# A change to a kernel

A Trainium2 kernel in raw Bass. Each change is traced through the code before it is run; then its result is given, and at the end why.

## The inputs

From the reference program:

~~~python
kernel_name = 'mk_conv_attn_hybrid_d2_conv_nchw256_r2_8e67aa'
~~~

The reference program's inputs, by name, type and shape:

~~~text
x: float32 [2, 128, 32, 32]
L0_conv_gn_weight: float32 [128]
L0_conv_gn_bias: float32 [128]
L0_conv_qkv_weight: float32 [384, 128]
L0_conv_out_weight: float32 [128, 128]
L0_conv_out_bias: float32 [128]
L1_attn_Wk: float32 [128, 128]
L1_attn_bk: float32 [128]
L1_attn_Wq: float32 [128, 128]
L1_attn_bq: float32 [128]
L1_attn_Wv: float32 [128, 128]
L1_attn_bv: float32 [128]
L1_attn_Wr: float32 [128, 128]
L1_attn_br: float32 [128]
L1_ffn_Wr: float32 [128, 8]
L1_ffn_br: float32 [8]
L1_ffn_ln_g: float32 [8, 128]
L1_ffn_ln_b: float32 [8, 128]
L1_ffn_W1: float32 [8, 128, 512]
L1_ffn_b1: float32 [8, 512]
L1_ffn_W2: float32 [8, 512, 128]
L1_ffn_b2: float32 [8, 128]
~~~

## The kernel

This version passes the check below. Parts that the changes do not touch are left out, as marked.

~~~python
import concourse.bass as bass
from concourse import mybir
from contextlib import ExitStack
from math import sqrt
def build_program(nc, x, gn_weight, gn_bias, qkv_weight, out_weight, out_bias, Wk, bk, Wq, bq, Wv, bv, Wr, br,
                  router_w, router_b, ln_g, ln_b, W1, b1, W2, b2, out):
    f32, f32r = mybir.dt.float32, mybir.dt.float32r
    i32, u32 = mybir.dt.int32, mybir.dt.uint32
    ALU, ACT, AX = mybir.AluOpType, mybir.ActivationFunctionType, mybir.AxisListType.X
    B, C, H_, W_ = x.shape
    L = H_ * W_
    P = 128
    J = L // P
    HALF = 512
    HEADS0, HD = 4, 32
    PAIRS = HEADS0 // 2
    UNITS = B * PAIRS
    QT, KT = L // P, L // P
    STEPS = 2 * KT
    SCORE_SCALE = 1.0 / sqrt(C)
    HEADS1, HK = 8, 16
    E, D, HID = W1.shape
    HC = HID // P
    TILES = (2 * L + E * (P - 1)) // P
    NT = B * TILES
# ... lines 26 to 31 stand in the diff
    EPS = 1e-5
    GROUPS = J // 2
    SPLIT = 3 * HD
    STACK = SPLIT + 2
    QH = QT // 2
    RING = 2 * QH + 1
    PLAIN_FIRST = RING - 1
    SLOTS = 2 * UNITS * RING
    xs = nc.dram_tensor("expert_in", (NT * P, RW), f32).ap()
    yt = nc.dram_tensor("token_out", (2 * B * L + 2 * TILES * P, D), f32).ap()
    ctx = ExitStack()
    with ctx:
# ... lines 44 to 47 left out
        def at(name, shape, dt, offset):
            size = 4
            for n in shape[1:]:
                size *= n
            return nc.alloc_sbuf_tensor_at(name, list(shape), dt, offset=start + offset), (offset + size + 31) // 32 * 32
        def sb(name, shape, dt=f32):
            t, end = at(name, shape, dt, room[0])
            room[0] = (end + 31) // 32 * 32
            return t
        def sem(name):
            return ctx.enter_context(nc.semaphore(name))
# ... lines 59 to 70 left out
        ones = sb("ones", [P, P])
# ... lines 72 to 78 left out
        above, _ = at("above", [P, 2, HALF], f32, room[0])
        X = sb("X", [P, B, L])
        kd_hi, kd_lo = ([at(f"{name}{b}", [P, HALF], f32r, room[0] + 4 * (L * b + HALF * i))[0] for b in range(B)]
                        for i, name in enumerate(("kd_hi", "kd_lo")))
        xn = sb("xn", [P, B, L])
        zeros, _ = at("zeros", [P, TILES, RW], f32, room[0])
        t2 = sb("t2", [P, B, J, P])
        X2 = sb("X2", [P, B, J, RW])
        kd = [at(f"kd{b}", [P, HALF], f32, room[0] - 4 * HALF * (b + 1))[0] for b in range(B)]
        Kd, o = at("Kd", [P, B, HEADS0, HALF], f32r, w2_at)
        assert o <= w2_at + 4 * E * HC * D
        XP = sb("XP", [P, B, J, P])
        probs = sb("probs", [P, 3, 2 * HALF])
        vT = sb("vT", [P, B, KT, C])
        attn = sb("attn", [P, B, L])
        wrow = attn[:, 0, :].rearrange("p (j c) -> p j c", j=8)
        gn_row, vrow = attn[0:2, 1, 0:P], attn[0:3 + 2 * E + E * HC, 1, P:2 * P]
        hl_at = room[0]
        q_hi, q_lo, k_hi, k_lo = ([sb(name, [P, L], f32r), at(name + "1", [P, L], f32r, 4 * L * i)[0]]
                                  for i, name in enumerate(("q_hi", "q_lo", "k_hi", "k_lo")))
        stack_at = room[0]
        Qs = sb("Qs", [P, B, HEADS0, L], f32r)
        Ks = sb("Ks", [P, B, HEADS0, L], f32r)
        QV, o = at("QV", [P, J, 2, P], f32, hl_at)
# ... lines 103 to 108 stand in the diff
                            for i in range(3))
        hot = xn[:, 0, 4 * P:4 * P + 2 * E * J].rearrange("p (w e j) -> p w e j", w=2, e=E)
        cmp = xn[:, 0, 5 * P:5 * P + TILES * E].rearrange("p (t e) -> p t e", e=E)
        XR, o = at("XR", [P, NBX, RW], f32, stack_at)
        XTT, o = at("XTT", [P, NB, P], f32, o)
        H1, o = at("H1", [P, NB, HID], f32, o)
        GT, o = at("GT", [P, 2, HC, P], f32, o)
        Y, o = at("Y", [P, NBY, D], f32, o)
        YG, o = at("YG", [P, B, 2 * J, D], f32, o)
        OUT, o = at("OUT", [P, B, L], f32, o)
        gates, o = at("gates", [P, B, 2 * J, P], f32, o)
        assert o <= stack_at + 2 * B * HEADS0 * L * 4
        gst = sb("gst", [P, B, 2, 6])
        gmv = sb("gmv", [P, B, 2])
        gtmp = sb("gtmp", [P, B, 4])
        ve = sb("ve", [P, 2 + 3 * B, J])
        rstd = sb("rstd", [P, 2 + 3 * B, J])
        lst = sb("lst", [P, J, 6])
        lmv = sb("lmv", [P, J, 2])
        pm = sb("pm", [P, 2, 2, QH])
# ... lines 129 to 136 stand in the diff
        lg = sb("lg", [P, J, E])
        lst2 = sb("lst2", [P, J, 4])
        top = sb("top", [P, J, 8])
        topi = sb("topi", [P, J, 8], u32)
        topf = sb("topf", [P, J, 2])
        wts = sb("wts", [P, B, J, 2])
        mask = sb("mask", [P, E, J])
        cnt_i = sb("cnt_i", [P, E], i32)
        cnt = sb("cnt", [P, 3, E])
# ... lines 146 to 151 left out
        assert start + room[0] <= nc.sbuf_usable_end
        ps = ctx.enter_context(nc.psum_tensor("ps", [P, 8 * HALF], f32))
        def bank(i, n=1):
            return ps[:, i * HALF:(i + n) * HALF]
# ... lines 156 to 158 left out
        stack_in = [sem(f"stack_in{u}") for u in range(UNITS)]
        stack_in_pool = sem("stack_in_pool")
        mrow_in = [sem(f"mrow_in{u}_{h}") for u in range(UNITS) for h in range(2)]
# ... lines 162 to 164 left out
        x_in = [sem(f"x_in{i}") for i in range(NBX)]
        y_sent = [sem(f"y_sent{i}") for i in range(NBY)]
        stored = sem("stored")
        dve_chain, pool_chain = sem("dve_chain"), sem("pool_chain")
        ident_ready, consts_ready = sem("ident_ready"), sem("consts_ready")
        wT_ready, wT_sb = sem("wT_ready"), sem("wT_sb")
        vcol_ready, vcol_sb = sem("vcol_ready"), sem("vcol_sb")
        gn_in, gn_out = sem("gn_in"), sem("gn_out")
        var_ready, rstd_ready = sem("var_ready"), sem("rstd_ready")
        xn_ready, resid_ready = sem("xn_ready"), sem("resid_ready")
        qkv_ready, hi_ready, qk_split, v_sb = sem("qkv_ready"), sem("hi_ready"), sem("qk_split"), sem("v_sb")
        kd_in = [sem(f"kd_in{u}") for u in range(UNITS)]
        kb_sb, kd_made, kd_hi_ready, kd_lo_ready = sem("kb_sb"), sem("kd_made"), sem("kd_hi_ready"), sem("kd_lo_ready")
        diff_ready, above_ready = sem("diff_ready"), sem("above_ready")
# ... lines 179 to 184 stand in the diff
        ekT_ready, ekT_sb = sem("ekT_ready"), sem("ekT_sb")
        qsub_ready, qexp_ready, qn_ready = sem("qsub_ready"), sem("qexp_ready"), sem("qn_ready")
        ctx_ready, ct_sb, m1_ready, m1_sb = sem("ctx_ready"), sem("ct_sb"), sem("m1_ready"), sem("m1_sb")
        qT_ready, qT_sb, att_ready, n2_ready = sem("qT_ready"), sem("qT_sb"), sem("att_ready"), sem("n2_ready")
        n2T_ready, n2T_sb, lg_ready = sem("n2T_ready"), sem("n2T_sb"), sem("lg_ready")
        lsub_ready, lexp_ready = sem("lsub_ready"), sem("lexp_ready")
        mask_ready, cum_ready, slots_ready, tab_ready = sem("mask_ready"), sem("cum_ready"), sem("slots_ready"), sem("tab_ready")
        x2_ready = sem("x2_ready")
        xT_ready, xT_sb, h_ready, h_sb = sem("xT_ready"), sem("xT_sb"), sem("h_ready"), sem("h_sb")
# ... lines 194 to 198 left out
        def head(u, hd):
            return 2 * (u % PAIRS) + hd
        SP_LOADS = 2
# ... lines 202 to 204 left out
        order = [(k, i) for k in range(2 * UNITS) for i in range(RING - 1)]
        for k in range(2 * UNITS):
            order.insert(min(RING * (k + 1), len(order)), (k, "rows"))
        assert len(order) == SLOTS
        place = {slot: g for g, slot in enumerate(order)}
        pairs = [g for g, (k, i) in enumerate(order) if i != "rows"]
        folded = pairs[PLAIN_FIRST:]
        nth_folded = {g: n for n, g in enumerate(folded)}
        AHEAD = RING + 4
        def slots_by(s):
            return min(SLOTS, AHEAD + -(-(SLOTS - AHEAD) * s // (2 * STEPS)))
        def new_slots(s):
            return range(slots_by(s), slots_by(s + 1))
        def slot_banks(g):
            return (6, 7) if g < AHEAD and g % 2 else (0, 1)
# ... lines 220 to 226 stand in the diff
                     57: "gates_exp", 58: "route choose", 60: "counts norm2"}
        LAYER1_AT_TILE = {"before": "residual project tokens_stats tokens keys keys_exp query_value0 query_value1 "
                                    "keyT queries_exp",
                          0: "queries queries_scaled context", 1: "fold", 2: "queryT queryT_sb", 3: "attend stats",
                          4: "norm", 5: "stats2 tokenT", 6: "tokenT_sb", 7: "logits", 8: "gates_exp",
                          9: "route choose counts norm2"}
        def run_parts(parts, where, step, b):
            for name in where.get(step, "").split():
                for part in parts.get(name, []):
                    part(b)
        def expert_steps(step, layer1):
            for s in range(LAST):
                step(s)
# ... lines 240 to 245 stand in the diff
                    for st, parts in ((Qs, (q_hi[b], q_hi[b], q_lo[b])), (Ks, (k_hi[b], k_lo[b], k_hi[b])))
                    for r, part in enumerate(parts)]
        def kd_loads(u, hd):
            b, n = u // PAIRS, head(u, hd)
            return [(Kd[r * HD:(r + 1) * HD, b, n, :].bitcast(f32), part[n * HD:(n + 1) * HD, :].bitcast(f32))
                    for r, part in enumerate((kd_hi[b], kd_lo[b], kd_hi[b]))]
        block = ctx.enter_context(nc.Block())
        @block.sync
        def _(sp):
            sp.dma_start(X[:, 0, :], x[0].rearrange("c h w -> c (h w)")).then_inc(ld_x[0], 16)
            for i, v in enumerate((gn_weight, gn_bias)):
                sp.dma_start(gn_row[i:i + 1, :], v.rearrange("(a c) -> a c", a=1)).then_inc(ld_gn, 16)
            sp.dma_start(X[:, 1, :], x[1].rearrange("c h w -> c (h w)")).then_inc(ld_x[1], 16)
            for i, v in enumerate((out_bias, bk, br)):
                sp.dma_start(vrow[i:i + 1, :], v.rearrange("(a c) -> a c", a=1)).then_inc(ld_vec, 16)
            for i, v in enumerate((ln_g, ln_b)):
# ... lines 262 to 264 left out
            sp.dma_start(bqv[:, 0, :], bq.rearrange("(a c) -> a c", a=1).broadcast_to([P, P])).then_inc(ld_rows, 16)
            sp.dma_start(bqv[:, 1, :], bv.rearrange("(a c) -> a c", a=1).broadcast_to([P, P])).then_inc(ld_rows, 16)
            sp.dma_start(rb[:, :], router_b.rearrange("(a c) -> a c", a=1).broadcast_to([P, E])).then_inc(ld_rows, 16)
            sp.dma_start(rw[:, :], router_w).then_inc(ld_rows, 16)
            sp.wait_ge(consts_ready, 1)
            sp.dma_start(Ks[SPLIT:STACK, :, :, :].bitcast(f32).rearrange("s b n (t q) -> s (b n t) q", q=P),
                         ones[:, :]).then_inc(ones_in, 16)
            def stacks(u):
                b = u // PAIRS
                sp.wait_ge(hi_ready, 2 * b + 2)
                sp.wait_ge(qk_split, 2 * b + 2)
                for hd in range(2):
                    for dst, src in stack_loads(u, hd)[0:SP_LOADS if u == 0 and hd else None]:
                        sp.dma_start(dst, src).then_inc(stack_in[u], 16)
            def max_rows(u, qh):
                b, k = u // PAIRS, 2 * u + qh
                sp.wait_ge(mrow_ready, k + 1)
                for hd in range(2):
                    dst = Qs[SPLIT:STACK, b, head(u, hd), qh * HALF:(qh + 1) * HALF]
                    sp.dma_start(dst.bitcast(f32).rearrange("s (t q) -> s t q", t=QH),
                                 mrow[hd * 2 * QH:(hd + 1) * 2 * QH, :].bitcast(f32)).then_inc(mrow_in[k], 16)
# ... lines 286 to 292 left out
            for u in range(PAIRS, UNITS):
                sp.wait_ge(stack_in[u], 16 * 12)
            sp.dma_start(w1[:, :, :], W1.rearrange("e d h -> d e h")).then_inc(ld_w1, 16)
            sp.dma_start(bias2[:, :, :].rearrange("p e h -> p (e h)"),
                         b2.rearrange("(a e) h -> a (e h)", a=1).broadcast_to([P, E * D])).then_inc(ld_b2, 16)
            for k in range(3, 2 * UNITS):
                max_rows(k // 2, k % 2)
            sp.wait_ge(slot_used, SLOTS)
            for e in range(E):
                sp.dma_start(w2[:, e, :, :], W2[e].rearrange("(c p) d -> p c d", p=P)).then_inc(ld_w2, 16)
            def load_tile(t):
                if t >= NBX:
                    sp.wait_ge(xT_sb, t - NBX + 1)
                sp.dma_start(XR[:, t % NBX, :], xs[t * P:(t + 1) * P, :]).then_inc(x_in[t % NBX], 16)
            def load_sent(b):
                for p in range(NBY):
                    sp.wait_ge(y_sent[p], 16 * len(range(p, (b + 1) * TILES, NBY)))
                for g in range(GROUPS):
                    src = yt[2 * b * L:2 * (b + 1) * L, :].rearrange("(p r) d -> p r d", p=P)[:, 4 * g:4 * g + 4, :]
# ... lines 312 to 323 left out
        def _(pool):
            chain = [0]
            def link(ins):
                chain[0] += 1
                ins.then_inc(pool_chain, 1)
                pool.wait_ge(pool_chain, chain[0])
            def select(t, pattern, base_, mult, op, fill):
                link(nc.gpsimd.affine_select(out=t, in_=t, compare_op=op, fill=fill, base=base_, pattern=pattern,
                                             channel_multiplier=mult))
# ... lines 333 to 341 left out
            nc.gpsimd.memset(ones[:, :], 1.0).then_inc(consts_ready, 1)
            def rsqrt(i):
                n = 1 if i < B else J
                pool.wait_ge(var_ready, i + 1)
                nc.gpsimd.tensor_tensor(rstd[:, i, 0:n], ve[:, i, 0:n], minus_half[:, 0:n], ALU.pow).then_inc(rstd_ready, 1)
            rsqrt(0)
            rsqrt(1)
            pool.wait_ge(hi_ready, 2)
            pool.wait_ge(qk_split, 2)
            for dst, src in stack_loads(0, 1)[SP_LOADS:]:
                pool.dma_start(dst, src).then_inc(stack_in_pool, 16)
# ... lines 353 to 356 left out
            def kd_stacks(u):
                pool.wait_ge(kd_lo_ready, u // PAIRS + 1)
                for hd in range(2):
                    for dst, src in kd_loads(u, hd):
# ... lines 361 to 372 left out
            nc.gpsimd.iota(t_iota[:, :, :], [[P, TILES], [0, E]], base=0, channel_multiplier=0,
                           allow_small_or_imprecise_dtypes=True)
            link(nc.gpsimd.memset(seg[:, :, :], 1.0))
            nc.gpsimd.memset(seg[:, :, 0:1], 0.0).then_inc(consts_ready, 1)
            link(nc.gpsimd.memset(zeros[:, :, :], 0.0))
            link(nc.gpsimd.iota(zeros[:, :, D], [[2, TILES]], base=2 * B * L, channel_multiplier=2 * TILES,
                                allow_small_or_imprecise_dtypes=True))
            pool.wait_ge(mhl_ready, 1)
            for b in range(B):
# ... lines 382 to 390 stand in the diff
                for j in range(J):
                    between(j)
                    for w in range(2):
                        pool.indirect_dma_start(xs[:, :], bass.IndirectOffsetOnAxis(ap=slots[:, b, w, j:j + 1], axis=0),
                                                X2[:, b, j, :], None).then_inc(scattered[b], 16)
            def send(t):
# ... lines 397 to 406 stand in the diff
                send(t)
            scatter(1, lambda j: None)
            for t in range(SENT_FIRST, NT):
                send(t)
        @block.scalar
        def _(act):
            for n in range(HEADS0):
                src = qkv_weight[n * SPLIT:(n + 1) * SPLIT, :].rearrange("(s i) c -> i s c", s=3)
                act.dma_start(wrow[n * HD:(n + 1) * HD, 0:3, :], src).then_inc(ld_wqkv, 16)
            for n, w in enumerate((out_weight, Wq, Wv, Wk, Wr)):
# ... lines 417 to 420 left out
            def split(b):
# ... lines 422 to 426 left out
                nc.scalar.activation(vT[:, b, :, :].rearrange("p t c -> p (t c)"), bank(2, 2), ACT.Copy).then_inc(v_sb, 1)
# ... lines 428 to 431 left out
                act.wait_ge(kd_made, b + 1)
                nc.scalar.activation(kd_hi[b][:, :], kd[b][:, :], ACT.Copy).then_inc(kd_hi_ready, 1)
            def max_above(g):
                if g in nth_folded:
                    n = nth_folded[g]
                    act.wait_ge(diff_ready, n + 1)
                    if n >= 2:
                        act.wait_ge(slot_used, folded[n - 2] + 1)
                    nc.scalar.activation(above[:, n % 2, :], bank(slot_banks(g)[1]), ACT.Relu).then_inc(above_ready, 1)
# ... lines 441 to 449 stand in the diff
                    act.wait_ge(xs_zeroed, 16 * B)
                nc.scalar.activation(t2[:, b, :, :].rearrange("p j c -> p (j c)"), bank(2 * b, 2),
                                     ACT.Copy).then_inc(t_sb, 1)
            def a_key_exp(b):
                act.wait_ge(kneg_ready, b + 1)
                nc.scalar.activation(EK, bank(0, 2), ACT.Exp, bias=kneg[:, 1:2],
                                     accum_out=ksum[:, 0:1]).then_inc(ek_ready, 1)
            def a_keyT(b):
                act.wait_ge(ekT_ready, b + 1)
                nc.scalar.activation(xn[:, 1, :], bank(0, 2), ACT.Copy).then_inc(ekT_sb, 1)
            def a_query_exp(b):
                act.wait_ge(qsub_ready, b + 1)
                q = QV[:, :, 0, :]
                nc.scalar.activation(q, q, ACT.Exp).then_inc(qexp_ready, 1)
# ... lines 464 to 469 left out
            def a_route(b):
                act.wait_ge(lsub_ready, b + 1)
                nc.scalar.activation(lg[:, :, :], lg[:, :, :], ACT.Exp).then_inc(lexp_ready, 1)
            layer1 = {"tokens_stats": [a_tokens], "keys_exp": [a_key_exp], "queries_exp": [a_keyT, a_query_exp],
# ... lines 474 to 487 left out
            for b in range(B):
                nc.scalar.activation(XP[:, b, :, :].rearrange("c j p -> c p j"), X[:, b, :].rearrange("c (p j) -> c p j", j=J),
                                     ACT.Identity, bias=vcol[:, 2:3]).then_inc(resid_ready, 1)
            act.wait_ge(resid_ready, B)
            for g in range(AHEAD):
                max_above(g)
            for s in range(UNITS * STEPS):
                exps(s // STEPS, s % STEPS)
# ... lines 496 to 498 left out
                run_parts(layer1, LAYER1_AT, s, 0)
# ... lines 500 to 546 left out
        def _(pe):
            pe.wait_ge(ident_ready, 1)
            pe.wait_ge(ld_gn, 16 * 2)
            nc.tensor.transpose(ps[:, 2 * HALF:2 * HALF + 2], gn_row, ident[0:2, 0:2]).then_inc(vcol_ready, 1)
            pe.wait_ge(ld_wqkv, 16 * HEADS0)
# ... lines 552 to 569 left out
            def queries_keys(b):
# ... lines 571 to 573 left out
                for i, at_ in ((0, 4), (1, 6)):
# ... lines 575 to 578 left out
                    for h in range(2):
                        last = nc.tensor.matmul(bank(at_ + h), wT[:, i, :], xn[:, b, h * HALF:(h + 1) * HALF],
                                                start=True, stop=True)
                    last.then_inc(qkv_ready, 1)
            def values_of(b):
# ... lines 584 to 587 left out
                for t in range(KT):
                    last = nc.tensor.matmul(ps[:, 2 * HALF + t * P:2 * HALF + (t + 1) * P],
                                            xn[:, b, t * P:(t + 1) * P], wT[:, 2, :], start=True, stop=True)
                last.then_inc(qkv_ready, 1)
            def max_first(g):
# ... lines 593 to 595 left out
                u, qh = k // 2, k % 2
                b = u // PAIRS
                if i == 0 and qh == 0:
                    if u == 0:
                        pe.wait_ge(stack_in[u], 16 * (6 + SP_LOADS))
                        pe.wait_ge(stack_in_pool, 16 * (6 - SP_LOADS))
                    else:
                        pe.wait_ge(stack_in[u], 16 * 12)
# ... lines 604 to 612 left out
                else:
                    pe.wait_ge(slot_used, before + 1)
                hd, t = i // QH, QH * qh + i % QH
                n = head(u, hd)
# ... lines 617 to 622 left out
                else:
                    nc.tensor.matmul(bank(slot_banks(g)[1]), q, Ks[0:SPLIT, b, n, 0:HALF], start=True, stop=True)
            def max_second(g):
                k, i = order[g]
                u, qh = k // 2, k % 2
                b = u // PAIRS
                before = before_in(g, range(SLOTS))
                if before is not None:
                    pe.wait_ge(slot_used, before + 1)
# ... lines 632 to 636 left out
                else:
                    hd, t = i // QH, QH * qh + i % QH
                    n = head(u, hd)
                    last = nc.tensor.matmul(o, Qs[0:SPLIT, b, n, t * P:(t + 1) * P], Ks[0:SPLIT, b, n, HALF:L],
                                            start=True, stop=True)
                last.then_inc(slot_ready, 1)
            def scores(u, step, hd):
                s = u * STEPS + step
                b, qh, kt = u // PAIRS, step // KT, step % KT
                if kt == 0 and hd == 0:
                    pe.wait_ge(mrow_in[2 * u + qh], 16 * 2)
                if s >= 2 and hd == 0:
                    pe.wait_ge(exp_done, s - 1)
                elif hd == 0:
                    pe.wait_ge(v_sb, B)
                    pe.wait_ge(qk_split, 2 * B)
                    pe.wait_ge(ones_in, 16)
                n = head(u, hd)
                last = nc.tensor.matmul(bank(2 + 2 * (s % 2) + hd), Ks[0:STACK, b, n, kt * P:(kt + 1) * P],
# ... lines 656 to 679 stand in the diff
                    pe.wait_ge(slot_used, SLOTS)
                else:
                    pe.wait_ge(exp_done, UNITS * STEPS - 1)
                for j in range(J):
                    nc.tensor.matmul(bank(2 * b, 2)[:, j * P:(j + 1) * P], XP[:, b, j, :], ident[:, :],
                                     start=j % 4 == 0, stop=False)
            def t_project(b):
                pe.wait_ge(o_used, 4 * b + 4)
                for j in range(J):
                    last = nc.tensor.matmul(bank(2 * b, 2)[:, j * P:(j + 1) * P], attn[:, b, j * P:(j + 1) * P], wT[:, 3, :],
# ... lines 690 to 726 left out
            def t_fold(b):
                pe.wait_ge(ct_sb, b + 1)
                nc.tensor.matmul(ps[:, HALF:HALF + P], CT, wT[:, 7, :], start=True, stop=True).then_inc(m1_ready, 1)
# ... lines 730 to 735 left out
            def t_attend(b):
                pe.wait_ge(qT_sb, b + 1)
                for h in range(2):
                    last = nc.tensor.matmul(bank(h), M1, QT_sb[:, h * HALF:(h + 1) * HALF], start=True, stop=True)
# ... lines 740 to 751 left out
            def t_counts(b):
                pe.wait_ge(mask_ready, b + 1)
                m = mask[:, :, :].rearrange("p e j -> p (e j)")
                nc.tensor.matmul(ps[:, HALF:HALF + E * J], upper[:, :], m, start=True, stop=True)
                nc.tensor.matmul(ps[:, HALF + E * J:HALF + 2 * E * J], ones[:, :], m, start=True,
                                 stop=True).then_inc(cum_ready, 1)
            layer1 = {"residual": [t_residual], "project": [t_project], "keys": [t_keys], "keyT": [t_keyT],
# ... lines 759 to 770 left out
            for g in range(AHEAD):
                max_first(g)
                max_second(g)
            for hd in range(2):
                scores(0, 0, hd)
            for s in range(UNITS * STEPS):
                new = new_slots(s)
                for g in new[0:1]:
                    max_first(g)
                if s + 1 < UNITS * STEPS:
                    for hd in range(2):
                        scores((s + 1) // STEPS, (s + 1) % STEPS, hd)
                for g in new[0:1]:
                    max_second(g)
                for g in new[1:2]:
                    max_first(g)
                if s == BEGIN_LAYER1:
# ... lines 788 to 800 stand in the diff
                pe.wait_ge(x_in[s % NBX], 16 * (s // NBX + 1))
                if s == 0:
                    pe.wait_ge(o_used, 2 * UNITS)
                if s >= 2:
                    pe.wait_ge(xT_sb, n - 1)
                nc.tensor.transpose(bank(6 + s % 2)[:, 0:P], XR[:, s % NBX, 0:D], ident[:, :]).then_inc(xT_ready, 1)
            expert_of = {}
            def load_expert(s):
                if s not in expert_of:
# ... lines 810 to 842 left out
            for b in range(B):
                pe.wait_ge(gate_ready[b], 2 * J)
                for g in range(GROUPS):
# ... lines 846 to 853 left out
                    for i in range(2):
                        j = 2 * g + i
                        o = bank(OUT_BANKS[k])[:, i * P:(i + 1) * P]
                        nc.tensor.matmul(o, t2[:, b, j, :], ident[:, :], start=True, stop=False)
# ... lines 858 to 861 left out
        def _(dve):
            chain = [0]
            def link(ins):
                chain[0] += 1
                ins.then_inc(dve_chain, 1)
                dve.wait_ge(dve_chain, chain[0])
            dve.wait_ge(vcol_ready, 1)
            nc.vector.tensor_copy(vcol[:, 0:2], ps[:, 2 * HALF:2 * HALF + 2]).then_inc(vcol_sb, 1)
            dve.wait_ge(vcol_sb, 1)
            gn_w, gn_b, bk_c, br_c = (vcol[:, i:i + 1] for i in (0, 1, 3, 4))
            def norm_mean(b):
                dve.wait_ge(ld_x[b], 16)
                for h in range(2):
                    last = nc.vector.bn_stats(gst[:, b, h, :], X[:, b, h * HALF:(h + 1) * HALF])
                link(last)
                nc.vector.bn_aggr(gmv[:, b, :], gst[:, b, :, :]).then_inc(gn_in, 1)
            def norm_variance(b):
# ... lines 879 to 882 left out
                nc.vector.scalar_tensor_tensor(gtmp[:, b, 1:2], d, d, gmv[:, b, 1:2], ALU.mult, ALU.add).then_inc(gn_in, 1)
                dve.wait_ge(gn_out, 2 * b + 2)
                nc.vector.tensor_scalar_add(ve[:, b, 0:1], bank(GN_BANK[b])[:, 1:2], EPS).then_inc(var_ready, 1)
            def norm_scale(b):
                dve.wait_ge(rstd_ready, b + 1)
                gm, sc = gtmp[:, b, 2:3], gtmp[:, b, 0:1]
                link(nc.vector.tensor_tensor(sc, rstd[:, b, 0:1], gn_w, ALU.mult))
                link(nc.vector.scalar_tensor_tensor(gtmp[:, b, 3:4], gm, sc, gn_b, ALU.mult, ALU.subtract))
                nc.vector.tensor_scalar(xn[:, b, :], X[:, b, :], sc, gtmp[:, b, 3:4], ALU.mult,
                                        ALU.subtract).then_inc(xn_ready, 1)
            def split(b, i):
                dve.wait_ge(hi_ready, 2 * b + i + 1)
                if i == 0:
                    nc.vector.scalar_tensor_tensor(q_lo[b][:, :], bank(4, 2), SCORE_SCALE, q_hi[b][:, :].bitcast(f32),
                                                   ALU.mult, ALU.subtract).then_inc(qk_split, 1)
# ... lines 898 to 902 left out
            def max_slot(g):
# ... lines 904 to 906 left out
                if i == "rows":
# ... lines 908 to 911 left out
                    dve.sem_inc(slot_used, 1)
                    return
                most = pm[:, k % 2, i // QH, i % QH:i % QH + 1]
                if g in nth_folded:
                    n = nth_folded[g]
                    dve.wait_ge(above_ready, n + 1)
                    nc.vector.tensor_tensor_reduce(above[:, n % 2, :], bank(base), above[:, n % 2, :], scale=1.0, scalar=-3.0e38,
                                                   op0=ALU.add, op1=ALU.max, accum_out=most).then_inc(slot_used, 1)
                else:
                    nc.vector.tensor_reduce(most, bank(base, 2), AX, ALU.max).then_inc(slot_used, 1)
                if i == RING - 2:
                    dve.wait_ge(slot_used, g + 1)
                    if k:
                        dve.wait_ge(slot_ready, place[k - 1, "rows"] + 1)
                    link(nc.vector.tensor_scalar_mul(mhl[:, :, 0, :], pm[:, k % 2, :, :], -1.0))
                    nc.vector.scalar_tensor_tensor(mhl[:, :, 1, :], pm[:, k % 2, :, :], -1.0, mhl[:, :, 0, :].bitcast(f32),
# ... lines 928 to 946 stand in the diff
                link(last)
                for j in range(J):
                    last = nc.vector.bn_aggr(lmv[:, j, :], lst[:, j, :])
                link(last)
                nc.vector.tensor_scalar_add(ve[:, i, :], lmv[:, :, 1], EPS).then_inc(var_ready, 1)
            def norm_apply(src, dst, i, done):
                dve.wait_ge(rstd_ready, i + 1)
                for j in range(J):
                    last = nc.vector.tensor_scalar(dst[:, j, :], src[:, j, :], lmv[:, j, 0:1], rstd[:, i, j:j + 1],
                                                   ALU.subtract, ALU.mult)
                last.then_inc(done, 1)
            def v_project(b):
                dve.wait_ge(t_sb, b + 1)
                norm_stats(t2[:, b, :, :], B + 3 * b)
            def v_tokens(b):
                norm_apply(t2[:, b, :, :], F, B + 3 * b, F_ready)
            def v_key_max(b):
                dve.wait_ge(keys_ready, b + 1)
                link(nc.vector.tensor_reduce(kneg[:, 0:1], bank(0, 2), AX, ALU.max, negate=True))
                nc.vector.tensor_scalar(kneg[:, 1:2], kneg[:, 0:1], bk_c, bk_c, ALU.subtract, ALU.add).then_inc(kneg_ready, 1)
            def v_query_value(b, h):
                dve.wait_ge(qv_ready, 2 * b + h + 1)
                nc.vector.tensor_tensor(QV[:, 4 * h:4 * h + 4, :, :].rearrange("p j w k -> p j (w k)"),
                                        bank(QV_BANK[b][h], 2).rearrange("p (j k) -> p j k", j=4),
                                        bqv[:, :, :].rearrange("p w k -> p (w k)").unsqueeze(1).broadcast_to([P, 4, 2 * P]),
                                        ALU.add).then_inc(qv_sb, 1)
            def spread_query(i):
                return qst[:, :, :, i].unsqueeze(3).broadcast_to([P, J, HEADS1, HK])
# ... lines 975 to 979 left out
            def v_queries(b):
                dve.wait_ge(qexp_ready, b + 1)
                q = QV[:, :, 0, :].rearrange("p j (h k) -> p j h k", k=HK)
                link(nc.vector.tensor_reduce(qst[:, :, :, 1], q, AX, ALU.add))
                link(nc.vector.reciprocal(qst[:, :, :, 2], qst[:, :, :, 1]))
            def v_queries_scaled(b):
                q = QV[:, :, 0, :].rearrange("p j (h k) -> p j h k", k=HK)
                nc.vector.tensor_tensor(q, q, spread_query(2), ALU.mult).then_inc(qn_ready, 1)
            def v_context(b):
                dve.wait_ge(ctx_ready, b + 1)
                nc.vector.tensor_tensor(CT, ps[:, 0:P], bmask[:, :], ALU.mult).then_inc(ct_sb, 1)
            def v_fold(b):
                dve.wait_ge(ek_ready, b + 1)
                link(nc.vector.reciprocal(ksum[:, 1:2], ksum[:, 0:1]))
                dve.wait_ge(m1_ready, b + 1)
                nc.vector.tensor_scalar_mul(M1, ps[:, HALF:HALF + P], ksum[:, 1:2]).then_inc(m1_sb, 1)
            def v_attend(b):
                dve.wait_ge(att_ready, b + 1)
                t = t2[:, b, :, :].rearrange("p j c -> p (j c)")
                link(nc.vector.scalar_tensor_tensor(t, bank(0, 2), br_c, t, ALU.add, ALU.add))
            def v_stats(b):
                norm_stats(t2[:, b, :, :], B + 3 * b + 1)
            def v_norm(b):
                norm_apply(t2[:, b, :, :], F, B + 3 * b + 1, n2_ready)
# ... lines 1004 to 1006 left out
            def v_norm2(b):
                norm_apply(F, X2[:, b, :, 0:D], B + 3 * b + 2, x2_ready)
            def spread_gate(i):
                return lst2[:, :, i].unsqueeze(2).broadcast_to([P, J, E])
            def v_gates(b):
                dve.wait_ge(lg_ready, b + 1)
                link(nc.vector.tensor_tensor(lg[:, :, :], ps[:, 0:J * E].rearrange("p (j e) -> p j e", j=J),
                                             rb[:, :].unsqueeze(1).broadcast_to([P, J, E]), ALU.add))
                link(nc.vector.tensor_reduce(lst2[:, :, 0], lg[:, :, :], AX, ALU.max))
                nc.vector.tensor_tensor(lg[:, :, :], lg[:, :, :], spread_gate(0), ALU.subtract).then_inc(lsub_ready, 1)
            def v_route(b):
                dve.wait_ge(lexp_ready, b + 1)
                link(nc.vector.tensor_reduce(lst2[:, :, 1], lg[:, :, :], AX, ALU.add))
                link(nc.vector.reciprocal(lst2[:, :, 2], lst2[:, :, 1]))
                link(nc.vector.tensor_tensor(lg[:, :, :], lg[:, :, :], spread_gate(2), ALU.mult))
# ... lines 1022 to 1028 left out
                nc.vector.tensor_copy(X2[:, b, :, D + 1], topi[:, :, 0])
                link(nc.vector.tensor_tensor(lst2[:, :, 3], top[:, :, 0], top[:, :, 1], ALU.add))
                link(nc.vector.reciprocal(lst2[:, :, 0], lst2[:, :, 3]))
                nc.vector.tensor_tensor(wts[:, b, :, :], top[:, :, 0:2],
                                        lst2[:, :, 0].unsqueeze(2).broadcast_to([P, J, 2]), ALU.mult)
            def v_choose(b):
                for w in range(2):
                    last = nc.vector.tensor_tensor(hot[:, w, :, :], iota_e[:, :].unsqueeze(2).broadcast_to([P, E, J]),
                                                   topf[:, :, w].unsqueeze(1).broadcast_to([P, E, J]), ALU.is_equal)
                link(last)
                nc.vector.tensor_tensor(mask[:, :, :], hot[:, 0, :, :], hot[:, 1, :, :], ALU.add).then_inc(mask_ready, 1)
            def v_slots(b):
                dve.wait_ge(cum_ready, b + 1)
                link(nc.vector.tensor_copy(tot.rearrange("p e j -> p (e j)"), ps[:, HALF + E * J:HALF + 2 * E * J]))
                link(nc.vector.tensor_tensor_scan(incl.rearrange("p e j -> p (e j)"),
                                                  seg[:, :, :].rearrange("p e j -> p (e j)"),
                                                  tot.rearrange("p e j -> p (e j)"), 0.0, ALU.mult, ALU.add))
# ... lines 1046 to 1049 left out
                link(nc.vector.tensor_tensor_scan(cnt[:, 1, :], ones[:, 0:E], cnt[:, 0, :], 0.0, ALU.mult, ALU.add))
                link(nc.vector.tensor_tensor(cnt[:, 2, :], cnt[:, 1, :], cnt[:, 0, :], ALU.subtract))
                link(nc.vector.tensor_tensor(slotv, slotv,
                                             cnt[:, 2, :].unsqueeze(2).broadcast_to([P, E, J]), ALU.add))
                link(nc.vector.tensor_tensor(slotv, slotv,
                                             ps[:, HALF:HALF + E * J].rearrange("p (e j) -> p e j", e=E), ALU.add))
                for w in range(2):
                    link(nc.vector.tensor_tensor(hot[:, w, :, :], hot[:, w, :, :], slotv, ALU.mult))
                    link(nc.vector.tensor_reduce(slotf[:, w, :], hot[:, w, :, :].rearrange("p e j -> p j e"), AX, ALU.add))
                nc.vector.tensor_scalar_add(slots[:, b, :, :], slotf[:, :, :], float(b * TILES * P)).then_inc(slots_ready, 1)
                link(nc.vector.tensor_tensor(cmp, t_iota[:, :, :],
                                             cnt[:, 1, :].unsqueeze(1).broadcast_to([P, TILES, E]), ALU.is_ge))
                link(nc.vector.tensor_reduce(tabf[:, :], cmp, AX, ALU.add))
# ... lines 1063 to 1065 left out
            layer1 = {"tokens_stats": [v_project], "tokens": [v_tokens], "keys": [v_key_max],
# ... lines 1067 to 1076 left out
            split(0, 0)
            norm_variance(1)
            split(0, 1)
            norm_scale(1)
            split(1, 0)
            split(1, 1)
            dve.wait_ge(vcol_sb, 2)
            for g in range(slots_by(0)):
                max_slot(g)
# ... lines 1086 to 1092 stand in the diff
                    norm_sums(o)
                for g in new[1:2]:
                    max_slot(g)
                if closing:
                    norm_reciprocal()
                for g in new[2:3]:
                    max_slot(g)
                if closing:
                    norm_product(o)
                for g in new[3:]:
                    max_slot(g)
                if s == BEGIN_LAYER1:
                    dve.wait_ge(ld_rows, 16 * 4)
                    dve.wait_ge(consts_ready, 2)
                run_parts(layer1, LAYER1_AT, s, 0)
            norm_sums(2 * UNITS - 1)
            norm_reciprocal()
            norm_product(2 * UNITS - 1)
# ... lines 1111 to 1118 left out
            def x_copy(s):
# ... lines 1120 to 1122 left out
                nc.vector.scalar_tensor_tensor(yidx[:, s:s + 1], XR[:, s % NBX, D + 1:D + 2], etab[:, s:s + 1],
                                               XR[:, s % NBX, D:D + 1], ALU.not_equal, ALU.add)
                nc.vector.tensor_scalar(XTT[:, s % NB, :], bank(6 + s % 2)[:, 0:P], vcol[:, bass.ds(e + 5, 1)],
                                        vcol[:, bass.ds(e + (5 + E), 1)], ALU.mult, ALU.add).then_inc(xT_sb, 1)
            def expert_step(s):
# ... lines 1128 to 1131 left out
                if is_tile(s):
# ... lines 1133 to 1138 left out
                    nc.vector.tensor_tensor(H1[:, s % NB, :].rearrange("p (c t) -> p c t", c=HC),
                                            bank(2 + s % 2).rearrange("p (c t) -> p c t", c=HC),
                                            b1T[:, e, :].unsqueeze(2).broadcast_to([P, HC, P]), ALU.add).then_inc(h_sb, 1)
                if is_tile(s + 2):
                    x_copy(s + 2)
                if is_tile(s - 1):
# ... lines 1145 to 1149 left out
                    nc.vector.tensor_tensor(Y[:, t % NBY, :], bank(4 + t % 2)[:, 0:D], bias2[:, e, :],
                                            ALU.add).then_inc(y_sb, 1)
                if 0 <= s - TILES < 2 * J:
                    i = s - TILES
                    nc.vector.tensor_scalar(gates[:, 0, i, :], ident[:, :], wts[:, 0, i // 2, i % 2:i % 2 + 1], None,
                                            ALU.mult).then_inc(gate_ready[0], 1)
# ... lines 1156 to 1177 left out
~~~

## The check

Each version is built for the chip and then run in the instruction-level simulator with its race detector on. The run must end, and the outputs must be finite and agree with the reference within bounds. A version can fail by a data race, a semaphore race, a deadlock, NaN or inf, wrong values, a read of memory that it has not written, or a refusal by the build. The simulator fills memory that was never written with NaN and refuses most reads of bytes that still belong to an earlier tile. The race detector takes semaphore waits and drains, with what follows from them, as order. Queue order serves between TensorE's matmuls and transposes, except in the row-tile case below; on another engine it does not order a compute instruction's write after an earlier compute instruction's read, whatever the distance. It also counts as data races, when nothing orders them, two engines on one PSUM bank and 32-partition quadrant, reads included; two matmuls from different row tiles of one tiling mode into one bank and quadrant; and two Pool instructions in which different Q7 cores both read or both write the same 16 partitions, the cores being counted from each operand's start partition. A wait on an engine's compute instruction covers its earlier compute instructions. Most reads of SBUF or PSUM bytes last written under another tensor's name are refused, padding included.

## Change 1, to the kernel above

~~~diff
--- before.py
+++ after.py
@@ -26,6 +26,9 @@
     NB = 3
     NBX = 8
     FILLERS = 7
+    NPR = 5
+    QUADS = UNITS * 2 * L // P // 4
+    QSPAN = 256
     NBY = 16
     SENT_FIRST = 9
     RW = D + 2
@@ -103,6 +106,18 @@
         QT_sb, o = at("QT_sb", [P, L], f32, o)
         F, o = at("F", [P, J, P], f32, o)
         assert o <= stack_at
+        probs_a, o = at("probs_a", [P, NPR - 3, 2 * HALF], f32, hl_at + 4 * 2 * L)
+        assert o <= stack_at
+        probs_b, o = at("probs_b", [P, NPR - 3, 2 * HALF], f32, stack_at + 4224)
+        assert 4224 >= 4 * NBX * RW and o <= stack_at + 4 * HEADS0 * L
+        def probs_of(s):
+            r = s % NPR
+            if r < 3:
+                return probs[:, r, :]
+            return (probs_a if s < UNITS * STEPS // B else probs_b)[:, r - 3, :]
+        def quad_sum(q):
+            return (X[:, 1, :], t2[:, 1, :, :].rearrange("p j c -> p (j c)"),
+                    X2[:, 1, :, :].rearrange("p j c -> p (j c)")[:, 0:L])[q % 3]
         EK, EKT = xn[:, 0, :], xn[:, 1, :].rearrange("p (j k) -> p j k", j=J)
         CT, M1 = xn[:, 0, 0:P], xn[:, 0, P:2 * P]
         tot, incl, slotv = (xn[:, 0, 2 * P + i * E * J:2 * P + (i + 1) * E * J].rearrange("p (e j) -> p e j", e=E)
@@ -129,8 +144,8 @@
         mhl = sb("mhl", [P, 2, 2, QH], f32r)
         mrow = sb("mrow", [4 * QH, P], f32r)
         rec_sums = sb("rec", [P, HALF])
-        rec, sums = rec_sums[0:64, :], rec_sums[64:128, :]
-        rec16 = sb("rec16", [P, HALF // 32])[64:128, :]
+        rec, sums = rec_sums[:, 0:QSPAN], rec_sums[:, QSPAN:2 * QSPAN]
+        rec8 = sb("rec8", [P, QSPAN // 32])
         kneg = sb("kneg", [P, 2])
         ksum = sb("ksum", [P, 2])
         qst = sb("qst", [P, J, HEADS1, 3])
@@ -179,6 +194,7 @@
         slot_ready, slot_used = sem("slot_ready"), sem("slot_used")
         mhl_ready, mrow_ready = sem("mhl_ready"), sem("mrow_ready")
         st_ready, exp_done, pv_done, o_used = sem("st_ready"), sem("exp_done"), sem("pv_done"), sem("o_used")
+        probs_added, sum_done = sem("probs_added"), sem("sum_done")
         proj_ready, t_sb, F_ready = sem("proj_ready"), sem("t_sb"), sem("F_ready")
         keys_ready, kneg_ready, ek_ready = sem("keys_ready"), sem("kneg_ready"), sem("ek_ready")
         qv_ready, qv_sb = sem("qv_ready"), sem("qv_sb")
@@ -220,7 +236,7 @@
         def before_in(g, slots):
             return max((x for x in slots if x < g and slot_banks(x) == slot_banks(g)), default=None)
         BEGIN_LAYER1 = 2 * STEPS + 1
-        LAYER1_AT = {BEGIN_LAYER1: "residual", 34: "project", 35: "tokens_stats tokens", 39: "keys",
+        LAYER1_AT = {BEGIN_LAYER1: "residual", 35: "project", 36: "tokens_stats tokens", 39: "keys",
                      40: "keys_exp", 41: "query_value0", 42: "query_value1", 44: "keyT", 45: "queries_exp",
                      46: "queries queries_scaled context", 47: "fold", 48: "queryT", 49: "queryT_sb",
                      50: "attend stats", 52: "norm stats2", 54: "tokenT", 55: "tokenT_sb", 56: "logits",
@@ -240,6 +256,12 @@
                 run_parts(layer1, LAYER1_AT_TILE, s, 1)
         def is_tile(t):
             return 0 <= t < NT
+        NORMS_AT = {(8, 3): 0, (12, 2): 1, (13, 1): 2}
+        LAST_QUAD = UNITS * STEPS - 4
+        def added_by(s):
+            return 3 * (s // 4) + max(1, s % 4) if s < LAST_QUAD + 2 else 3 * (QUADS - 1) + 1
+        def query_span(o, i):
+            return bank(6)[64 * i:64 * i + 64, QSPAN * (o % 2):QSPAN * (o % 2) + QSPAN]
         def stack_loads(u, hd):
             b, n = u // PAIRS, head(u, hd)
             return [(st[r * HD:(r + 1) * HD, b, n, :].bitcast(f32), part[n * HD:(n + 1) * HD, :].bitcast(f32))
@@ -382,9 +404,25 @@
                 v = xs[b * TILES * P:(b + 1) * TILES * P, :].rearrange("(p r) d -> p r d", p=P)
                 pool.dma_start(v, zeros[:, :, :]).then_inc(xs_zeroed, 16)
             pool.wait_ge(xs_zeroed, 16 * B)
-            for b in range(B):
+            def row_numbers(b):
                 link(nc.gpsimd.iota(X2[:, b, :, D], [[2, J]], base=2 * b * L, channel_multiplier=2 * J,
                                     allow_small_or_imprecise_dtypes=True))
+            def add_probs(q, i):
+                s = 4 * q + i
+                pool.wait_ge(exp_done, s + 1)
+                if i == 1 and q >= 3:
+                    pool.wait_ge(sum_done, (q - 3) // 2 + 1)
+                if i > 1:
+                    pool.wait_ge(probs_added, added_by(s - 1))
+                nc.gpsimd.tensor_tensor(quad_sum(q), probs_of(s - 1) if i == 1 else quad_sum(q), probs_of(s),
+                                        ALU.add).then_inc(probs_added, 1)
+            row_numbers(0)
+            pool.wait_ge(resid_ready, B)
+            for q in range(QUADS):
+                for i in range(1, 4 if q < QUADS - 1 else 2):
+                    add_probs(q, i)
+                    if (q, i) in NORMS_AT:
+                        rsqrt(B + NORMS_AT[q, i])
             def scatter(b, between):
                 pool.wait_ge(slots_ready, b + 1)
                 pool.wait_ge(x2_ready, b + 1)
@@ -397,10 +435,9 @@
                 pool.wait_ge(y_sb, t + 1)
                 pool.indirect_dma_start(yt[:, :], bass.IndirectOffsetOnAxis(ap=yidx[:, t:t + 1], axis=0),
                                         Y[:, t % NBY, :], None).then_inc(y_sent[t % NBY], 16)
-            rsqrt(B)
-            rsqrt(B + 1)
-            rsqrt(B + 2)
             scatter(0, lambda j: rsqrt(B + 3) if j == 3 else None)
+            pool.wait_ge(sum_done, 2 * UNITS)
+            row_numbers(1)
             rsqrt(B + 4)
             rsqrt(B + 5)
             for t in range(SENT_FIRST):
@@ -441,9 +478,14 @@
             def exps(u, step):
                 s = u * STEPS + step
                 act.wait_ge(st_ready, s + 1)
-                if s >= 3:
-                    act.wait_ge(pv_done, s - 2)
-                nc.scalar.activation(probs[:, s % 3, :], bank(2 + 2 * (s % 2), 2), ACT.Exp).then_inc(exp_done, 1)
+                if s == 3:
+                    act.wait_ge(stack_in[0], 16 * (6 + SP_LOADS))
+                    act.wait_ge(stack_in_pool, 16 * (6 - SP_LOADS))
+                    act.wait_ge(stack_in[1], 16 * 12)
+                if s >= NPR:
+                    act.wait_ge(pv_done, s - NPR + 1)
+                    act.wait_ge(probs_added, added_by(s - NPR))
+                nc.scalar.activation(probs_of(s), bank(2 + 2 * (s % 2), 2), ACT.Exp).then_inc(exp_done, 1)
             def a_tokens(b):
                 act.wait_ge(proj_ready, b + 1)
                 if b == 0:
@@ -656,24 +698,42 @@
                                         Qs[0:STACK, b, n, qh * HALF:(qh + 1) * HALF], start=True, stop=True)
                 if hd:
                     last.then_inc(st_ready, 1)
-            def values(u, step, hd):
-                s = u * STEPS + step
-                b, qh, kt = u // PAIRS, step // KT, step % KT
-                o = 2 * u + qh
-                if hd == 0:
-                    pe.wait_ge(exp_done, s + 1)
-                    if kt == 0:
-                        if o >= 2:
-                            pe.wait_ge(o_used, o - 1)
-                        else:
-                            pe.wait_ge(slot_used, AHEAD)
-                n = head(u, hd)
-                for i, w in ((hd, vT[:, b, kt, n * HD:(n + 1) * HD]), (2 + hd, ones[:, 0:HD])):
-                    last = nc.tensor.matmul(bank(6 + o % 2)[i * HD:(i + 1) * HD, :], w,
-                                            probs[:, s % 3, hd * HALF:(hd + 1) * HALF],
-                                            start=kt == 0, stop=kt == KT - 1)
-                if hd:
-                    last.then_inc(pv_done, 1)
+            def values(s):
+                u, step = s // STEPS, s % STEPS
+                b, kt = u // PAIRS, step % KT
+                o = s // KT
+                pe.wait_ge(exp_done, s + 1)
+                if kt == 0:
+                    if o >= 2:
+                        pe.wait_ge(o_used, o - 1)
+                    else:
+                        pe.wait_ge(slot_used, AHEAD)
+                for i in range(2):
+                    for hd in range(2):
+                        n = head(u, hd)
+                        last = nc.tensor.matmul(query_span(o, i)[hd * HD:(hd + 1) * HD, :],
+                                                vT[:, b, kt, n * HD:(n + 1) * HD],
+                                                probs_of(s)[:, hd * HALF + i * QSPAN:hd * HALF + (i + 1) * QSPAN],
+                                                start=kt == 0, stop=kt == KT - 1)
+                last.then_inc(pv_done, 1)
+            def sums_of(o):
+                parts = [quad_sum(2 * o), quad_sum(2 * o + 1)]
+                if o < 2 * UNITS - 1:
+                    pe.wait_ge(probs_added, added_by(KT * o + KT - 1))
+                else:
+                    pe.wait_ge(probs_added, added_by(LAST_QUAD))
+                    parts += [probs_of(LAST_QUAD + 2), probs_of(LAST_QUAD + 3)]
+                if o >= 2:
+                    pe.wait_ge(o_used, o - 1)
+                c = QSPAN * (o % 2)
+                for n, part in enumerate(parts):
+                    for i in range(2):
+                        for hd in range(2):
+                            r = (2 * i + hd) * HD
+                            last = nc.tensor.matmul(bank(7)[r:r + HD, c:c + QSPAN], ones[:, 0:HD],
+                                                    part[:, hd * HALF + i * QSPAN:hd * HALF + (i + 1) * QSPAN],
+                                                    start=n == 0, stop=n == len(parts) - 1)
+                last.then_inc(sum_done, 1)
             def t_residual(b):
                 pe.wait_ge(resid_ready, b + 1)
                 if b == 0:
@@ -788,13 +848,15 @@
                     pe.wait_ge(consts_ready, 2)
                     pe.wait_ge(ld_rows, 16 * 4)
                 run_parts(layer1, LAYER1_AT, s, 0)
-                for hd in range(2):
-                    values(s // STEPS, s % STEPS, hd)
+                values(s)
+                if s % KT == 1 and s > KT:
+                    sums_of(s // KT - 1)
                 for g in new[1:2]:
                     max_second(g)
                 for g in new[2:]:
                     max_first(g)
                     max_second(g)
+            sums_of(2 * UNITS - 1)
             run_parts(layer1, LAYER1_AT_TILE, "before", 1)
             def x_transpose(s):
                 n = s
@@ -928,19 +990,25 @@
                                                    ALU.mult, ALU.subtract).then_inc(mhl_ready, 1)
             def norm_sums(o):
                 dve.wait_ge(pv_done, (o + 1) * KT)
+                dve.wait_ge(sum_done, o + 1)
                 if o:
                     dve.wait_ge(o_used, o)
-                link(nc.vector.transpose(sums[:, :], bank(6 + o % 2)[64:128, :]))
+                c = QSPAN * (o % 2)
+                link(nc.vector.transpose(sums, bank(7)[:, c:c + QSPAN]))
             def norm_reciprocal():
-                link(nc.vector.reciprocal(rec16[:, :], sums[:, :].rearrange("p (k c) -> p k c", c=32)[:, :, 0]))
-                link(nc.vector.transpose(rec[:, :].rearrange("p (k c) -> p k c", c=32),
-                                         rec16[:, :].unsqueeze(2).broadcast_to([64, HALF // 32, 32])))
+                link(nc.vector.reciprocal(rec8[:, :], sums.rearrange("p (k c) -> p k c", c=32)[:, :, 0]))
+                link(nc.vector.transpose(rec.rearrange("p (k c) -> p k c", c=32),
+                                         rec8[:, :].unsqueeze(2).broadcast_to([P, QSPAN // 32, 32])))
             def norm_product(o):
                 u, qh = o // 2, o % 2
                 b, pair = u // PAIRS, u % PAIRS
-                place = attn[64 * pair:64 * pair + 64, b, :].rearrange("c (j p) -> c p j", j=J)[:, qh * 64:(qh + 1) * 64, :]
-                nc.vector.tensor_tensor(place, bank(6 + o % 2)[0:64, :].rearrange("c (p j) -> c p j", j=J),
-                                        rec[:, :].rearrange("c (p j) -> c p j", j=J), ALU.mult).then_inc(o_used, 1)
+                place = attn[64 * pair:64 * pair + 64, b, :].rearrange("c (j p) -> c p j", j=J)
+                for i in range(2):
+                    at_ = qh * 64 + i * 32
+                    last = nc.vector.tensor_tensor(place[:, at_:at_ + 32, :],
+                                                   query_span(o, i).rearrange("c (p j) -> c p j", j=J),
+                                                   rec[64 * i:64 * i + 64, :].rearrange("c (p j) -> c p j", j=J), ALU.mult)
+                last.then_inc(o_used, 1)
             def norm_stats(src, i):
                 for j in range(J):
                     last = nc.vector.bn_stats(lst[:, j, :], src[:, j, :])
@@ -1086,7 +1154,7 @@
             for s in range(UNITS * STEPS):
                 new = new_slots(s)
                 o = s // KT - 1
-                closing = s % KT == 1 and s > KT
+                closing = s % KT == 2 and s > KT
                 for g in new[0:1]:
                     max_slot(g)
                 if closing:
~~~

### Trace

1. The diff, hunk by hunk.
- Constants: NPR=5, QUADS=4·2·1024/128/4=16, QSPAN=256.
- Buffers: `probs_a` (two slots at hl_at+8192), `probs_b` (two slots at stack_at+4224). `quad_sum` reuses X[:,1], t2[:,1] and X2[:,1].
- `rec`/`sums` become [128,256] halves of `rec_sums`; `rec8` is [128,8].
- New semaphores `probs_added` and `sum_done`.
- LAYER1_AT: project 34→35, tokens 35→36.
- Helpers `added_by`, and `query_span(o,i)` = bank 6, partitions 64i..64i+63, columns 256·(o%2)...
- Pool: 46 adds, rsqrt 2..4 between them, `row_numbers(1)` moved after scatter(0).
- ACT: exps rotate five slots, with waits at s==3 and s>=5.
- PE: `values(s)` writes bank 6 for every o; `sums_of(o)` writes bank 7.
- DVE: `norm_sums` and `norm_product` read banks 7 and 6; closing moves to s%8==2.

2. Counting `probs_added`. `added_by(0)=1`, (1)=1, (2)=2, (3)=3, (4)=4, (31)=24, (60)=(61)=46, (62)=46. Pool makes 15·3+1=46 increments. exps(5) waits for 1, which covers the add of steps 0 and 1. Steps 62 and 63 are never added, and `parts += [probs_of(LAST_QUAD + 2), probs_of(LAST_QUAD + 3)]` sums them directly. values(63) has already waited for exp_done 64. The counts agree.

3. Is a quad buffer rewritten too early? Quad q-3 belongs to o=(q-3)//2, and the wait is `sum_done >= (q-3)//2+1`. q=3 (steps 12, 13) needs sums_of(0), issued at PE step 9. q=5 (step 20) needs sums_of(1), at step 17. q=15 (step 60) needs sums_of(6), at step 57. Each is met before it is needed, so there is neither an overwrite nor a cycle here.

4. Old contents of the quad buffers. X[:,1] is read by the residual pass, and Pool waits `resid_ready, B`. `above` covers X[:,0] only. t2[:,1] lies under `zeros`, whose DMAs are waited for by `xs_zeroed`. `kd0` and `kd1` lie in X2[:,1], where the old iota already wrote at this point on Pool, and exp_done comes after the ACT reads. The first add of each quad writes all 1024 elements under the new name, so no stale name is read.

5. `probs_a` covers k_hi and k_lo of batch 0 and ends at stack_at. Their DMA readers are waited for at s==3. Could that wait deadlock? Slot order puts (2,0) at g=17; slots_by(2)=17, so PE issues it in step 2 before scores(3), and its own stack_in[1] wait comes first. Hence st_ready 4 already implies these loads. The last `probs_a` step is 29. F and QT_sb overlay it later: F is written at step 36, after DVE's step-34 wait on sum_done 4 and pv_done 32. That closes it.

6. `probs_b` starts 64 bytes past XR's 4160 bytes and ends at stack_at+12416, inside the 16384 bytes of Qs batch 0. Its first write is at s=33, after st_ready 34, hence after all batch-0 scores on PE. XTT, H1 and GT come after DVE waits for sum_done 8. No fault.

7. Pool's rsqrt placements. rsqrt(2) follows the add of step 35 and needs DVE's step-36 statistics. Those need a_tokens after exps(36), which needs added_by(31)=24, and project at PE step 35, which needs o_used 4 from DVE step 34. All are reachable with Pool stopped. rsqrt(3) after step 50 and rsqrt(4) after step 53 match DVE steps 50 and 52. exps(50) and exps(52) need adds only up to steps 45 and 47. No cycle shows.

8. Bank 7. sums_of(o+1) runs at PE step 8(o+2)+1. values at step 8(o+2) has already waited `o_used, o+1`, which includes norm_product(o), and DVE's transpose of bank 7 precedes it. PE and DVE are therefore ordered on bank 7. Slots g<13 also use banks 6 and 7, and values(0) waits slot_used 13.

9. Bank 6. Before, consecutive o alternated banks with `bank(6 + o % 2)`. Now both parities live in bank 6 and differ only by columns, on the same four quadrants. Does anything keep `norm_product(o)` (DVE read) away from values of o+1 (PE write)? At kt=0 the wait is `pe.wait_ge(o_used, o - 1)`, so for o+1 it asks only for products up to o-1. Product o is not covered.

10. By hand for o=3. PE step 32 starts o=4 after o_used 3, meaning products 0..2. PE step 33 runs values(33), then sums_of(3). DVE step 34 waits pv_done 32 and sum_done 4, transposes, takes the reciprocal, and reads bank 6 partitions 0..63 and 64..127, columns 256..511. PE step 34 runs values(34), which waits exp_done 35 and writes bank 6, columns 0..255, in all quadrants. The new slots ended at slots_by(32)=72, so no slot wait links them. The o_used 4 wait of project comes only at step 35, after values(34). exps(34) needs pv_done 30 and added_by(29), neither behind product 3. DVE has no wait on pv_done 35. The pair is unordered.

11. Do slot waits help at an earlier o? For o=0, new_slots(10) is 32 and 33. DVE's product follows slot 33, whose second half PE issues after values(10), so values(10) is ordered before the read. PE step 11 waits for slot 33 to be used, but that increment precedes `norm_product(0)` on DVE. values(11) then needs only exp_done 12 and writes bank 6 beside the read. The slot-wait lines are partly unseen, but step 34 has no slots and does not rest on them.

12. Would disjoint columns excuse it? The Trainium skill's PSUM page says that two engines on one bank and quadrant collide even at disjoint columns, and that guarding must go by bank × quadrant. The check counts such a pair as a data race. The accumulate bits are harmless here: o is complete when o+1's start=True clears them.

13. New operands: Pool adds touch SBUF only; DVE's 32×32-block transpose reads fp32 PSUM; matmul outputs start at 0/32/64/96 and stay within one bank. None looks refused. The one fault found is the bank-6 conflict between `norm_product(o)` and `values` of o+1. It can be met first around step 11 and is plainly unordered at step 34. The forecast is a data race report on PSUM bank 6.

Verdict before the run: it fails with a data race (chance of passing: 6 in 100).

### Result

The version failed with a data race.

~~~text
PsumBankConflict: PSUM bank conflict (core 0): DVE READ(ps) and the earlier PE WRITE(ps) both use PSUM bank 6, partitions 0-31, and nothing orders them: the earlier instruction is PE instruction #185 and engine DVE is only synchronized with PE instructions through #179.
Prior Instruction I-2649 :  PE Matmult wait:S[exp_done]>=12 out=[dt.float32@ps_set+3328:[[4096, 32], [1, 256]]] in=[dt.float32@probs_82_set+1024:[[3072, 128], [1, 256]], dt.float32@vT_83_set+384:[[2048, 128], [1, 32]]] start_tensor_calc=False stop_tensor_calc=False tile_size=(128, 32) tile_position=(0, 0) 
Current Instruction I-5972 : DVE TensorTensor wait:S[dve_chain]>=16 out=[dt.float32@attn_84_set:[[2048, 64], [1, 32], [128, 8]]] in=[dt.float32@ps_set+3072:[[4096, 64], [1, 256]], dt.float32@rec_118_set:[[512, 64], [1, 256]]] op=AluOpType.mult 
~~~

## Trying a fix

Steps 9 and 11 found it: PE #185, waiting `exp_done` 12, is `values(11)` at ps+3328; DVE reads ps+3072 for `norm_product(0)`, synchronized only through #179. Consecutive `o` must alternate banks. Sums must follow their values' bank, since bank 7 would otherwise collide.

~~~diff
--- before.py
+++ after.py
@@ -262,5 +262,5 @@
             return 3 * (s // 4) + max(1, s % 4) if s < LAST_QUAD + 2 else 3 * (QUADS - 1) + 1
         def query_span(o, i):
-            return bank(6)[64 * i:64 * i + 64, QSPAN * (o % 2):QSPAN * (o % 2) + QSPAN]
+            return bank(6 + o % 2)[64 * i:64 * i + 64, 0:QSPAN]
         def stack_loads(u, hd):
             b, n = u // PAIRS, head(u, hd)
@@ -726,10 +726,9 @@
                 if o >= 2:
                     pe.wait_ge(o_used, o - 1)
-                c = QSPAN * (o % 2)
                 for n, part in enumerate(parts):
                     for i in range(2):
                         for hd in range(2):
                             r = (2 * i + hd) * HD
-                            last = nc.tensor.matmul(bank(7)[r:r + HD, c:c + QSPAN], ones[:, 0:HD],
+                            last = nc.tensor.matmul(bank(6 + o % 2)[r:r + HD, QSPAN:2 * QSPAN], ones[:, 0:HD],
                                                     part[:, hd * HALF + i * QSPAN:hd * HALF + (i + 1) * QSPAN],
                                                     start=n == 0, stop=n == len(parts) - 1)
@@ -994,6 +993,5 @@
                 if o:
                     dve.wait_ge(o_used, o)
-                c = QSPAN * (o % 2)
-                link(nc.vector.transpose(sums, bank(7)[:, c:c + QSPAN]))
+                link(nc.vector.transpose(sums, bank(6 + o % 2)[:, QSPAN:2 * QSPAN]))
             def norm_reciprocal():
                 link(nc.vector.reciprocal(rec8[:, :], sums.rearrange("p (k c) -> p k c", c=32)[:, :, 0]))
~~~

Values and sums of `o` share bank 6 + o % 2 in disjoint halves. For `o` up to 5, the next PE write there, values of `o + 2`, waits for `o_used` at `o + 1`, which covers both DVE reads. The sums' start clears bits only after the values are complete, so no total is lost. The bank footprint returns to the passing version's. What remains is a second fault in the overlaid buffers or in left-out lines, which the trace did not find. Chance of passing: 82 in 100.

The patched version passed the check.

The pass confirms that the bank conflict is gone and no other fault shows in the check; it was not run on a chip. The patch cures the fault without a new wait, giving up only the split of values and sums between banks 6 and 7. Waiting at `kt == 0` for the preceding product instead would deadlock: that product needs sums that PE issues only one step later. Moving `sums_of(o)` earlier would not be enough for the early outputs, because DVE closes an output two steps later, after slots that PE issues behind that wait; the closing would have to move too. No run tested the sums hunks alone.

## Why change 1 failed

The deciding rule is in the check's text: two engines on one bank and quadrant need an order. The Trainium skill's PSUM page agrees: they collide even at disjoint columns, raising an error and mostly corrupting reads. A chip would be harmed whenever the accesses overlap; not run. Before the change, the same `o_used` wait was enough because the bank alternated with `o`.

The trace in hindsight. The forecast of the trace was right. Steps 9 to 12 decided it, and step 11 named the reported pair. Its slot-33 wait rested partly on left-out lines; #179 and #185 fit it.

Step 8 is false at the last output: "sums_of(o+1) runs at PE step 8(o+2)+1". For o=6 that is step 65, but `sums_of(7)` follows step 63, and no `values` at step 64 waits first. Its `o_used` wait of 6 covers products 0 to 5, not `transpose` 6. What orders that is `mask_ready` in `t_counts(0)` at step 60, since DVE's step-58 closing comes before `v_choose`. The patched version puts sums 6 and 7 in different banks.

The later pass settles the doubts about Pool cycles and overlays, for the simulator only.

To carry over. When a change merges accumulators that alternated between PSUM banks into column halves of one bank, check that every matmul of the next output is ordered, before or after, against each other engine's reads of the previous output in the quadrants it shares with them, because disjoint columns do not separate two engines.
